# A change to a kernel

A Trainium2 kernel in raw Bass. Each change is traced through the code before it is run; then its result is given, and at the end why.

## The kernel

This version passes the check below. Parts that the changes do not touch are left out, as marked.

~~~python
import concourse.bass as bass
from concourse import mybir
from contextlib import ExitStack, contextmanager
FP32 = mybir.dt.float32
FP32R = mybir.dt.float32r
BF16 = mybir.dt.bfloat16
INT32 = mybir.dt.int32
UINT32 = mybir.dt.uint32
ALU = mybir.AluOpType
ACT = mybir.ActivationFunctionType
AX = mybir.AxisListType
C = 128
IMAGES, N = 16, 256
TOKENS = IMAGES * N
TILES = TOKENS // 128
H, D = 8, 16
# ... lines 17 to 21 left out
E2, K2 = 16, 2
# ... lines 23 to 28 left out
S2, S3 = slot_tiles(E2, K2), slot_tiles(E3, K3)
# ... lines 30 to 33 left out
        def sb(n, shape, dt=FP32):
            return ctx.enter_context(nc.sbuf_tensor(f"{name}_{n}", shape, dt))
# ... lines 36 to 51 left out
def spatial_gate(nc, x, x_in, w, xf, tokens, consts, ps):
    with stage(nc, "gate") as (sb, sem):
# ... lines 54 to 59 left out
        prob = sb("prob", [128, 2, 2, N])
        weighted = sb("weighted", [128, 2, 2, N])
# ... lines 62 to 83 left out
        prob_ready = sem("prob_ready")
# ... lines 85 to 97 left out
        tokens_ready = sem("tokens_ready")
        chained = sem("chained")
        with nc.Block() as block:
            @block.tensor
            def _(pe):
# ... lines 103 to 114 left out
                for m in range(IMAGES // 2):
                    pe.wait_ge(xn_ready, 2 * m + 2)
                    if m >= 2:
                        pe.wait_ge(prob_ready, m - 1)
# ... lines 119 to 136 left out
                def turn_out(m):
                    pe.wait_ge(out_ready, m + 1)
                    if m >= 2:
                        pe.wait_ge(tokens_ready, m - 1)
# ... lines 141 to 158 left out
            def _(act):
                act.wait_ge(var_ready, 1)
                nc.scalar.activation(square, dev, ACT.Sqrt).then_inc(std_ready, 1)
                for m in range(IMAGES // 2):
# ... lines 163 to 165 left out
                    for a in range(2):
                        b = 2 * m + a
                        last = nc.scalar.activation(prob[:, m % 2, a, :], ps[:, 1 + m % 2, a * N:(a + 1) * N], ACT.Exp,
                                                    bias=peak[:, b:b + 1], accum_out=total[:, b:b + 1])
                    last.then_inc(prob_ready, 1)
# ... lines 171 to 182 left out
                for m in range(IMAGES // 2 + 2):
# ... lines 184 to 189 left out
                    if m >= 2:
                        act.wait_ge(out_turned, m - 1)
                        nc.scalar.activation(tokens[:, 4 * m - 8:4 * m - 4, :].rearrange("p a c -> p (a c)"),
                                             ps[:, 5 + m % 2, :], ACT.Copy).then_inc(tokens_ready, 1)
            @block.gpsimd
            def _(pool):
                for m in range(IMAGES // 2):
                    pool.wait_ge(prob_ready, m + 1)
                    if m >= 2:
                        pool.wait_ge(pooled_part, m - 1)
                    nc.gpsimd.tensor_tensor(weighted[:, m % 2], prob[:, m % 2], xn[:, 2 * m:2 * m + 2, :],
# ... lines 201 to 210 left out
            def _(dve):
# ... lines 212 to 247 left out
                for m in range(IMAGES // 2 + 2):
# ... lines 249 to 253 left out
                    if m >= 2:
                        dve.wait_ge(weighted_ready, m - 1)
                        nc.vector.tensor_reduce(out=pooled[:, 2 * m - 4:2 * m - 2], in_=weighted[:, (m - 2) % 2],
                                                axis=AX.X, op=ALU.add).then_inc(pooled_part, 1)
                dve.wait_ge(prob_ready, IMAGES // 2)
# ... lines 259 to 296 left out
def attend(nc, xf, tokens, rows, weights, consts, q_bias, key_scales, v_bias, o_bias, pick, window_mask, gate, logits,
# ... lines 298 to 302 left out
    LAG = 5
    COUNT = 2 * IMAGES
    SLOTS = 4 * COUNT
    SCORE, KEY_SCORE, PROJECT, HEADS, TURN, MISC = 0, 2, 4, 5, 6, 7
    with stage(nc, "attend") as (sb, sem):
        query = sb("query", [128, 3, N])
        key = sb("key", [128, 3, 2, N])
# ... lines 310 to 317 stand in the diff
        normedT = sb("normedT", [128, 2, 128])
        stats = sb("stats", [128, 2, 2, 6])
# ... lines 320 to 328 left out
        odd_ready = sem("odd_ready")
        v_projected = sem("v_projected")
        vaug_ready = sem("vaug_ready")
# ... lines 332 to 336 left out
        maxT_ready = sem("maxT_ready")
        key_scored = sem("key_scored")
        prob_ready = sem("prob_ready")
        causal_kept = sem("causal_kept")
        masked = sem("masked")
        weighted = sem("weighted")
# ... lines 343 to 346 left out
        normed_turned = sem("normed_turned")
        normedT_ready = sem("normedT_ready")
        out_projected = sem("out_projected")
        tokens_ready = sem("tokens_ready")
# ... lines 351 to 358 left out
        logits_taken = sem("logits_taken")
        def runs(n):
            return 0 <= n < COUNT
        def windowed(n):
# ... lines 363 to 371 stand in the diff
            @block.gpsimd
            def _(pool):
                nc.gpsimd.memset(parts[:].bitcast(FP32), 0.0).then_inc(zeros_set, 1)
                nc.gpsimd.memset(vaug[:], 0.0).then_inc(zeros_set, 1)
                pool.wait_ge(zeros_set, 2)
                nc.gpsimd.memset(vaug[:, :, :, :, :, 16:17], 1.0).then_inc(zeros_set, 1)
# ... lines 378 to 381 left out
                                            o_bias[:, None, :].to_broadcast([128, 8, C]), ALU.add)\
                        .then_inc(bias_added, 1)
# ... lines 384 to 390 stand in the diff
                        .then_inc(causal_kept, 1)
                    pool.wait_ge(causal_kept, k + 1)
# ... lines 393 to 395 left out
                def normalise_rows(n):
# ... lines 397 to 402 left out
                    for a in range(2):
                        t = 2 * image(n) + a
# ... lines 405 to 414 stand in the diff
                def project(n):
                    if n >= 1:
                        pe.wait_ge(query_ready, n)
# ... lines 418 to 423 stand in the diff
                        mm = nc.tensor.matmul(ps[:, PROJECT, i * N:(i + 1) * N], weights[windowed(n)]["qk"][:, i, :],
# ... lines 425 to 434 stand in the diff
                    mm.then_inc(v_projected, 1)
                def score_pairs(s):
                    t = s - LAG
                    first, second = [], []
                    if s < SLOTS:
# ... lines 440 to 442 left out
                            pe.wait_ge(even_ready, n + 1)
                        if m == 2:
# ... lines 445 to 455 stand in the diff
                        rows = slice(32 * groups[i], 32 * groups[i] + 32)
                        a, from_, width, at = piece
                        return nc.tensor.matmul(ps[:, SCORE + i, at:at + width], query[rows, n % 3, a * 128:(a + 1) * 128],
                                                key[rows, n % 3, odd, from_:from_ + width], start=not windowed(n),
                                                stop=not windowed(n) or a == 1)
                    def less_maximum(i, block):
                        n, m = t // 4, t % 4
                        groups, odd = tiles(m)
                        rows = slice(32 * groups[i], 32 * groups[i] + 32)
                        b, from_, width, at = block
                        nc.tensor.matmul(ps[:, KEY_SCORE + i, at:at + width], pick[rows, odd, :],
                                         maxT[rows, n % 2, from_:from_ + width], start=True, stop=False)
                    def by_key(i, block):
                        n, m = t // 4, t % 4
                        groups, odd = tiles(m)
                        rows = slice(32 * groups[i], 32 * groups[i] + 32)
                        b, from_, width, at = block
                        return nc.tensor.matmul(ps[:, KEY_SCORE + i, at:at + width],
# ... lines 474 to 491 stand in the diff
                        pe.wait_ge(max_ready, s)
                    for i in range(2):
                        for c in range(0, 128, columns):
                            nc.tensor.matmul(ps[c:c + columns, SCORE + i, 0:384], window_mask[:, 0:128][:, c:c + columns],
# ... lines 496 to 502 stand in the diff
                def weigh(n, g):
                    if g == 0:
                        pe.wait_ge(vaug_ready, n + 1)
                        if n >= 1:
                            pe.wait_ge(heads_ready, n)
                    if windowed(n):
                        pe.wait_ge(masked, 4 * (n - IMAGES) + 2 * g + 2)
                    else:
                        pe.wait_ge(prob_ready, 4 * n + 2 * g + 2)
# ... lines 512 to 519 stand in the diff
                    pe.wait_ge(heads_ready, n + 1)
                    if n >= 1:
                        pe.wait_ge(normedT_ready, n)
                    if n >= 3:
                        pe.wait_ge(rowsT_ready, n - 2)
                    for g in range(2):
                        for a in range(2):
                            mm = nc.tensor.transpose(ps[:, TURN, (2 * g + a) * 128:(2 * g + a + 1) * 128],
                                                     heads[:, g, a, :], ident)
                    mm.then_inc(heads_turned, 1)
                def turn_normed(n):
# ... lines 531 to 533 left out
                    mm.then_inc(normed_turned, 1)
                def project_out(n):
                    pe.wait_ge(normedT_ready, n + 1)
                    pe.wait_ge(odd_ready, min(n + 5, COUNT))
# ... lines 538 to 544 stand in the diff
                    pe.wait_ge(rows_ready, n + 1)
                    pe.wait_ge(normed_ready, min(2 * n + 6, 2 * COUNT))
                    for a in range(2):
                        mm = nc.tensor.transpose(ps[:, TURN, N + a * 128:N + (a + 1) * 128],
                                                 rows[:, 2 * image(n) + a, 0:C], ident)
                    mm.then_inc(rows_turned, 1)
# ... lines 551 to 591 stand in the diff
            def _(act):
                def take_query(n):
                    act.wait_ge(qk_projected, n + 1)
                    if n >= 3:
                        act.wait_ge(key_scored, 8 * n - 16)
                    if not windowed(n):
                        took = nc.scalar.activation(query[:, n % 3, :], ps[:, PROJECT, 0:N], ACT.Identity,
                                                    bias=q_bias[:, 0:1])
                    else:
                        took = nc.scalar.activation(query[:, n % 3, :], ps[:, PROJECT, 0:N], ACT.Copy)
                    took.then_inc(query_ready, 1)
                def take_even(n):
                    key_scale = key_scales[:, windowed(n)]
                    nc.scalar.activation(key[:, n % 3, 0, :], ps[:, PROJECT, N:2 * N], ACT.Identity,
                                         scale=key_scale[:, 0:1], bias=key_scale[:, 2:3]).then_inc(even_ready, 1)
                def take_max(n):
                    act.wait_ge(max_turned, n + 1)
                    if n >= 2:
                        act.wait_ge(key_scored, 8 * (n - 1))
# ... lines 611 to 620 stand in the diff
                    if n >= 1:
                        act.wait_ge(heads_turned, n)
                    nc.scalar.activation(heads[:].rearrange("p g a n -> p (g a n)"), ps[:, HEADS, :],
                                         ACT.Copy).then_inc(heads_ready, 1)
                def take_normed(n):
                    act.wait_ge(normed_turned, n + 1)
                    if n >= 1:
                        act.wait_ge(out_projected, n)
                    nc.scalar.activation(normedT[:].rearrange("p a n -> p (a n)"), ps[:, TURN, 0:N],
                                         ACT.Copy).then_inc(normedT_ready, 1)
                def take_rows(n):
                    act.wait_ge(rows_turned, n + 1)
                    if not windowed(n):
                        out = xf[:, n * N:(n + 1) * N]
                    else:
                        if n >= IMAGES + 2:
                            act.wait_ge(logits_done, n - IMAGES - 1)
                        out = rowsT[:, n % 2, :]
# ... lines 639 to 661 stand in the diff
                    dve.wait_ge(even_ready, n + 1)
                    key_scale = key_scales[:, windowed(n)]
                    nc.vector.tensor_scalar(key[:, n % 3, 1, :], ps[:, PROJECT, N:2 * N], key_scale[:, 1:2],
# ... lines 665 to 677 stand in the diff
                            last = nc.vector.tensor_tensor(
                                out, got, v_bias[:].rearrange("p (r g d) -> p g r d", g=2, d=D), ALU.add)
                    last.then_inc(vaug_ready, 1)
                def maximum(s):
                    (r, _), odd = tiles(s % 4)
                    dve.wait_ge(scored, 2 * s + 2)
                    width = 192 if windowed(s // 4) else 256
                    last = nc.vector.tensor_reduce(out=negmax[:, s // 4 % 2, :, r:r + 2, odd].rearrange("p a r -> p r a"),
                                                   in_=ps[:, SCORE:SCORE + 2, 0:2 * width].rearrange(
# ... lines 687 to 701 left out
                def normalise(n):
                    dve.wait_ge(heads_turned, n + 1)
                    turned = ps[:, TURN, :].rearrange("p (g a r d) -> p g a r d", g=2, a=2, r=4)
                    nc.vector.reciprocal(recip[:], turned[:, :, :, :, 16].rearrange("p g a r -> p (g a r)"))\
                        .then_inc(recip_ready, 1)
                    dve.wait_ge(recip_ready, n + 1)
                    if n >= 1:
                        dve.wait_ge(normed_turned, n)
                    for a in range(2):
                        nc.vector.tensor_tensor(
                            normed[:, a].rearrange("p (r g d) -> p g r d", g=2, d=D), turned[:, :, a, :, 0:16],
                            recip[:].rearrange("p (g a r) -> p g a r", g=2, a=2)[:, :, a, :, None]
                            .to_broadcast([128, 2, 4, 16]), ALU.mult).then_inc(normed_ready, 1)
                def add_out(n):
                    dve.wait_ge(out_projected, n + 1)
# ... lines 717 to 723 stand in the diff
                    for a in range(2):
                        last = nc.vector.bn_stats(stats[:, n % 2, a, :], tokens[:, 2 * image(n) + a, :])
                    last.then_inc(stats_ready, 1)
                    dve.wait_ge(stats_ready, n + 1)
                    if n >= 2:
                        dve.wait_ge(rows_ready, n - 1)
                    for a in range(2):
                        last = nc.vector.bn_aggr(spread[:, n % 2, a, :], stats[:, n % 2, a, :])
                    last.then_inc(spread_ready, 1)
                def take_logits(n):
# ... lines 734 to 762 stand in the diff
              "linear": None}[mode]
    blocks = {"softmax": [(0, 0, 256, 0), (1, 0, 256, 256)], "window": [(0, 0, 192, 0), (1, 128, 128, 192)],
              "linear": [(0, 0, 256, 0), (1, 128, 128, 256)]}[mode]
    WIDE = sum(m for _, _, m, _ in blocks)
    ROOM = 384 if mode == "window" else WIDE
    LAG = 6
    with stage(nc, mode) as (sb, sem):
# ... lines 770 to 774 left out
        vaug = sb("vaug", [128, 2, 2, H, 32])
        prob = sb("prob", [128, H, ROOM])
# ... lines 777 to 779 left out
        normedT = sb("normedT", [128, 2, 128])
# ... lines 781 to 793 left out
        vaug_ready = sem("vaug_ready")
# ... lines 795 to 801 left out
        maxT_ready = sem("maxT_ready")
        key_scored = sem("key_scored")
        prob_ready = sem("prob_ready")
        causal_kept = sem("causal_kept")
        masked = sem("masked")
        weighted = sem("weighted")
# ... lines 808 to 811 left out
        normed_turned = sem("normed_turned")
        normedT_ready = sem("normedT_ready")
        out_projected = sem("out_projected")
        tokens_ready = sem("tokens_ready")
        SCORE, KEY_SCORE, HEADS, MISC = 2, 4, 6, 7
        VALUES, OUTPUT = (MISC, MISC) if softmax else (2, 3)
# ... lines 818 to 831 left out
        AT = {
            "softmax": {
                "project": 1, "high": 1, "low": 2, "spread": (4, 5, 5, 7), "queries": (4, 6), "keys": (5, 7),
                "project_v": 0, "values": 0, "weigh": (3, 7), "take_heads": 6, "turn_heads": 2, "normalise": 2,
                "turn_normed": 4, "take_normed": 5, "project_out": 7, "add_out": 7,
            },
            "window": {
                "project": 1, "high": 1, "low": 2, "spread": (4, 5, 6, 7), "queries": (4, 6), "keys": (5, 7),
                "project_v": 0, "values": 1, "weigh": (3, 7), "take_heads": 7, "turn_heads": 2, "normalise": 3,
                "turn_normed": 5, "take_normed": 5, "project_out": 7, "add_out": 7,
            },
            "linear": {
                "project": 1, "high": 0, "low": 2, "spread": (4, 5, 6, 7), "queries": (4, 6), "keys": (5, 7),
                "project_v": 0, "values": 0, "weigh": (3, 6), "take_heads": 7, "turn_heads": 1, "normalise": 1,
                "turn_normed": 5, "take_normed": 5, "project_out": 7, "add_out": 7,
            },
        }[mode]
        def runs(n):
            return not isinstance(n, int) or 0 <= n < IMAGES
        def after(n, images):
            return not isinstance(n, int) or n >= images
        def lagging(n, u, k):
            return (n, u, k - LAG) if k >= LAG else (n - 1, 1 - u, k + H - LAG)
        with nc.Block() as block:
            @block.gpsimd
            def _(pool):
                if softmax:
                    nc.gpsimd.memset(parts[:].bitcast(FP32), 0.0).then_inc(zeros_set, 1)
                nc.gpsimd.memset(vaug[:], 0.0).then_inc(zeros_set, 1)
                pool.wait_ge(zeros_set, 2 if softmax else 1)
                nc.gpsimd.memset(vaug[:, :, :, :, 16:17], 1.0).then_inc(zeros_set, 1)
# ... lines 863 to 867 left out
                def keep_window(n, u, k):
                    pool.wait_ge(prob_ready, 8 * n + k + 1)
                    both = prob[:, k - 1:k + 1, :].rearrange("p h (b n) -> p h b n", b=2)
                    causal, window = both[:, :, :, 0:128], both[:, :, :, 64:192]
# ... lines 872 to 882 left out
                if mode == "window":
                    nc.gpsimd.memset(prob[:, :, WIDE:], 0.0).then_inc(zeros_set, 1)
# ... lines 885 to 899 left out
            def _(pe):
# ... lines 901 to 924 left out
                def project_v(n, u):
                    pe.wait_ge(xs_ready[u], 8 * n + 16 - 8 * u)
                    if softmax and after(n, 2):
                        pe.wait_ge(tokens_ready, n - 1)
                    if after(n, 1):
                        pe.wait_ge(vaug_ready, n)
                    for a in range(2):
                        mm = nc.tensor.matmul(ps[:, VALUES, a * 128:(a + 1) * 128], xs[:, u, a * 128:(a + 1) * 128],
                                              w["v"][:], start=True, stop=True)
                    mm.then_inc(v_projected, 1)
# ... lines 935 to 938 left out
                def score(n, u, k):
                    stacks(n, k)
                    if k == 3 and after(n, 1):
                        pe.wait_ge(maxT_ready, 2 * n)
                    if k == 7:
                        pe.wait_ge(maxT_ready, 2 * n + 1)
# ... lines 945 to 953 left out
                    for a, first, m, at in pieces:
# ... lines 955 to 967 left out
                def key_score(n, u, k):
                    stacks(n, k)
                    if softmax and k % 4 == 0:
                        pe.wait_ge(maxT_ready, 2 * n + k // 4 + 1)
                    if after(n, 1) or k >= 2:
                        pe.wait_ge(prob_ready, 8 * n + k - 1)
                    rows = slice(64 * (k % 2), 64 * (k % 2) + 64)
                    q, key = stack[rows, u, k // 2, :], stack[rows, u, 4 + k // 2, :]
                    bank = ps[:, KEY_SCORE + k % 2, :]
                    for b, first, m, at in blocks:
# ... lines 978 to 984 left out
                def weigh(n, u, g):
                    if g == 0:
                        pe.wait_ge(vaug_ready, n + 1)
# ... lines 988 to 991 left out
                    else:
                        pe.wait_ge(prob_ready, 8 * n + 4 * g + 4)
# ... lines 994 to 998 left out
                    for b, first, m, at, start, stop in products:
                        for h in range(4):
                            c = g * N + first
                            mm = nc.tensor.matmul(ps[32 * h:32 * h + 32, HEADS, c:c + m],
                                                  vaug[:, u, b, 4 * g + h, :],
                                                  prob[:, 4 * g + h, at:at + m], start=start, stop=stop,
                                                  skip_group_check=mode == "window")
                    mm.then_inc(weighted, 1)
                def turn_heads(n):
                    pe.wait_ge(heads_ready, n + 1)
                    if softmax:
                        pe.wait_ge(vaug_ready, IMAGES if isinstance(n, int) and n == IMAGES - 1 else n + 2)
                        if after(n, 1):
                            pe.wait_ge(tokens_ready, n)
                    elif after(n, 1):
                        pe.wait_ge(normedT_ready, n)
                    for g in range(2):
                        for a in range(2):
                            mm = nc.tensor.transpose(ps[:, MISC, (2 * g + a) * 128:(2 * g + a + 1) * 128],
                                                     heads[:, g, a, :], ident[:])
                    mm.then_inc(heads_turned, 1)
                def turn_normed(n):
                    pe.wait_ge(normed_ready, 2 * n + 2)
                    for a in range(2):
                        mm = nc.tensor.transpose(ps[:, MISC, a * 128:(a + 1) * 128],
                                                 normed[:, a].rearrange("p g h d -> p (g h d)"), ident[:])
                    mm.then_inc(normed_turned, 1)
                def project_out(n):
                    pe.wait_ge(normedT_ready, n + 1)
                    if not softmax and after(n, 1):
                        pe.wait_ge(tokens_ready, n)
                    for a in range(2):
                        mm = nc.tensor.matmul(ps[:, OUTPUT, a * 128:(a + 1) * 128], normedT[:, a, :], w["o"][:],
                                              start=True, stop=True)
                    mm.then_inc(out_projected, 1)
# ... lines 1034 to 1036 left out
                def step(n, u):
                    for k in range(H):
# ... lines 1039 to 1042 left out
                        if k == AT["project_v"] and runs(n - 1):
                            project_v(n - 1, 1 - u)
# ... lines 1045 to 1048 left out
                        if k == AT["turn_heads"] and runs(n - 2):
# ... lines 1050 to 1067 left out
            def _(act):
# ... lines 1069 to 1093 left out
                def take_max(n, g):
                    act.wait_ge(max_turned, 2 * n + g + 1)
                    if after(n, 1):
                        act.wait_ge(key_scored, 8 * n + 4 * g - 4)
                    nc.scalar.activation(maxT[:, g, :], ps[:, SCORE + max_bank[g], 0:N],
                                         ACT.Copy).then_inc(maxT_ready, 1)
                def exponential(n, u, k):
                    act.wait_ge(key_scored, 8 * n + k + 1)
                    if after(n, 1):
                        act.wait_ge(weighted, 2 * n + k // 4 - 1)
                    nc.scalar.activation(prob[:, k, 0:WIDE], ps[:, KEY_SCORE + k % 2, 0:WIDE],
                                         ACT.Exp).then_inc(prob_ready, 1)
                def take_heads(n):
                    act.wait_ge(weighted, 2 * n + 2)
                    if after(n, 1):
                        act.wait_ge(heads_turned, n)
                    nc.scalar.activation(heads[:].rearrange("p g a n -> p (g a n)"), ps[:, HEADS, :],
                                         ACT.Copy).then_inc(heads_ready, 1)
                def take_normed(n):
                    act.wait_ge(normed_turned, n + 1)
                    if after(n, 1):
                        act.wait_ge(out_projected, n)
# ... lines 1116 to 1143 left out
            def _(dve):
# ... lines 1145 to 1171 left out
                def take_values(n, u):
# ... lines 1173 to 1175 left out
                    if after(n, 2):
                        dve.wait_ge(weighted, 2 * n - 2)
                    for a in range(2):
                        out = vaug[:, u, a, :, 0:16]
                        got = ps[:, VALUES, a * 128:(a + 1) * 128].rearrange("p (h d) -> p h d", d=D)
# ... lines 1181 to 1185 left out
                    last.then_inc(vaug_ready, 1)
# ... lines 1187 to 1199 left out
                def split_max(n, g):
# ... lines 1201 to 1205 left out
                    both = negmax[:, g, :, None, :].to_broadcast([128, 2, 2, 4])
                    high_part, low_part = parts[:, g, :, :, 0:4], parts[:, g, :, :, 4:8]
                    if mode == "softmax":
                        nc.vector.tensor_copy(high_part, both).then_inc(high_max, 1)
# ... lines 1210 to 1212 left out
                    else:
                        nc.vector.tensor_scalar(high_part, both, -1.0, None, ALU.mult).then_inc(high_max, 1)
# ... lines 1215 to 1220 left out
                def causal(n, u, k):
                    dve.wait_ge(key_scored, 8 * n + k + 1)
                    if after(n, 1):
                        dve.wait_ge(weighted, 2 * n + k // 4 - 1)
                    nc.vector.tensor_tensor(prob[:, k, :], ps[:, KEY_SCORE + k % 2, 0:WIDE],
                                            mask["keep"][:], ALU.mult).then_inc(prob_ready, 1)
                def normalise(n):
                    dve.wait_ge(heads_turned, n + 1)
                    turned = ps[:, MISC, :].rearrange("p (g a h d) -> p g a h d", g=2, a=2, h=4)
                    for g in range(2):
                        nc.vector.reciprocal(recip[:, g], turned[:, g, :, :, 16]).then_inc(recip_ready, 1)
                    dve.wait_ge(recip_ready, 2 * n + 2)
                    if after(n, 1):
                        dve.wait_ge(normed_turned, n)
                    for a in range(2):
                        nc.vector.tensor_tensor(
                            normed[:, a], turned[:, :, a, :, 0:16],
                            recip[:, :, a, :, None].to_broadcast([128, 2, 4, 16]), ALU.mult).then_inc(normed_ready, 1)
                def add_out(n):
                    dve.wait_ge(out_projected, n + 1)
                    if o_bias is not None and not after(n, 1):
                        dve.wait_ge(bias_added, TILES // 8)
                    at = tokens[:, bass.ds(2 * n, 2), :]
                    nc.vector.tensor_tensor(at, at, ps[:, OUTPUT, 0:N].rearrange("p (a c) -> p a c", a=2),
                                            ALU.add).then_inc(tokens_ready, 1)
# ... lines 1246 to 1273 left out
def layer_norm(nc, name, tokens, normed, xf, ident, ps, gate=None):
    CHUNK = 8 if gate is None else 4
    CHUNKS = TILES // CHUNK
    with stage(nc, name) as (sb, sem):
# ... lines 1278 to 1288 left out
        with nc.Block() as block:
            @block.vector
            def _(dve):
# ... lines 1292 to 1316 left out
                def normalise(c):
                    dve.wait_ge(scale_ready, c + 1)
                    for t in range(c * CHUNK, (c + 1) * CHUNK, 2):
                        last = nc.vector.tensor_scalar(normed[:, t, :], tokens[:, t, :], mean[:, t:t + 1],
                                                       rstd[:, t:t + 1], ALU.subtract, ALU.mult)
                    last.then_inc(dve_normed, 1)
# ... lines 1323 to 1392 left out
def route(nc, name, experts, taken, tiles, given, bias, consts, normed, slots, position, tile_expert, weight, counts,
          tile_choice, ps, beside=None):
    with stage(nc, name) as (sb, sem):
        wide = [128, TILES, experts]
# ... lines 1397 to 1409 left out
        width = slots.shape[1]
# ... lines 1411 to 1423 left out
        with nc.Block() as block:
# ... lines 1425 to 1428 left out
                nc.tensor.matmul(ps[:, 0, 0:TILES * experts], consts["before"][:], flat, start=True,
                                 stop=True).then_inc(counted, 1)
# ... lines 1431 to 1445 left out
            def _(sp):
                sp.wait_ge(zero_set, 2 if width > C else 1)
# ... lines 1448 to 1465 left out
            def _(dve):
                link = link_on(dve, chained)
                got = ps[:, 7, 0:TILES * experts].rearrange("p (t e) -> p t e", e=experts)
# ... lines 1469 to 1565 left out
        at = s * 128 if isinstance(s, int) else sp.snap(s * 128)
# ... lines 1567 to 1596 left out
        mm = nc.tensor.matmul(ps[:, bank + r % 2, c * 128:(c + 1) * 128], own[:, r % ring, c * 128:(c + 1) * 128],
                              xT[:, r % 4, :], start=True, stop=True)
    mm.then_inc(up_done, 1)
def expert_sums(nc, slots, tile_expert, w1T, partial, consts, ps):
    with stage(nc, "sums") as (sb, sem):
# ... lines 1602 to 1608 left out
        TURN, UP = 0, 2
# ... lines 1610 to 1658 left out
def mix_means(nc, partial, tile_choice, w2, inverse, weight, tokens, consts, ps):
    PARTS = TILES * E2 // 128
    PER = 128 // E2
    with stage(nc, "mix") as (sb, sem):
# ... lines 1663 to 1674 left out
        with nc.Block() as block:
# ... lines 1676 to 1715 left out
            def _(dve):
# ... lines 1717 to 1729 left out
                dve.wait_ge(product_done, E2)
# ... lines 1731 to 1743 left out
def expert_outputs(nc, slots, outputs, tile_expert, experts, b1_rows, consts, ps):
    with stage(nc, "expert") as (sb, sem):
# ... lines 1746 to 1750 left out
        before = sb("before", [128, 2, F])
# ... lines 1752 to 1760 left out
        TURN, UP, DOWN, BIAS = 0, 2, 4, 6
# ... lines 1762 to 1897 left out
def build(nc, a, out):
    with ExitStack() as ctx:
        def sb(name, shape, dt=FP32, into=ctx):
            return into.enter_context(nc.sbuf_tensor(name, shape, dt))
        def sem(name):
            return ctx.enter_context(nc.semaphore(name))
        ps = ctx.enter_context(nc.psum_tensor("ps", [128, 8, 512], FP32))
# ... lines 1905 to 1909 left out
        consts, at = {}, 0
        for k, width in CONSTS.items():
# ... lines 1912 to 1938 left out
        slots = nc.dram_tensor("slots", (S2 * 128, C), FP32, kind="Internal").ap()
# ... lines 1940 to 1951 left out
        with ExitStack() as prep:
# ... lines 1953 to 1965 left out
            with nc.Block() as block:
# ... lines 1967 to 1997 left out
                def _(pe):
# ... lines 1999 to 2005 left out
                    nc.tensor.transpose(ps[:, 3, 0:E2], raw_gate[:], consts["ident"][0:E2, 0:E2]).then_inc(turned, 1)
# ... lines 2007 to 2087 left out
def constants():
# ... lines 2089 to 2091 left out
    by_query = [row + 128 * i - column for i in range(2)]
    by_key = [column - (row + 128 * i) for i in range(2)]
    def blocks(first, second):
# ... lines 2095 to 2138 left out
~~~

## The check

Each version is built for the chip and then run in the instruction-level simulator with its race detector on. The run must end, and the outputs must be finite and agree with the reference within bounds. A version can fail by a data race, a semaphore race, a deadlock, NaN or inf, wrong values, a read of memory that it has not written, or a refusal by the build. The simulator fills memory that was never written with NaN and refuses most reads of bytes that still belong to an earlier tile.

## Change 1, to the kernel above

~~~diff
--- before.py
+++ after.py
@@ -310,8 +310,8 @@
         negmax = sb("negmax", [128, 2, 2, 4, 2])
         parts = sb("parts", [128, 2, 128], FP32R)
         maxT = sb("maxT", [128, 2, N], FP32R)
-        vaug = sb("vaug", [128, 2, 2, 2, 4, 32])
-        prob = sb("prob", [128, 4, 2 * 512])
+        vaug = sb("vaug", [128, 3, 2, 2, 4, 32])
+        prob = sb("prob", [128, 2, 4, 2 * 512])
         heads = sb("heads", [128, 2, 2, 128])
         recip = sb("recip", [128, 16])
         normed = sb("normed", [128, 2, 128])
@@ -363,9 +363,9 @@
             return n >= IMAGES
         def image(n):
             return n % IMAGES
-        def of_pair(m, in_window):
-            room = 384 if in_window else 512
-            return prob[:, m, 0:2 * room].rearrange("p (h n) -> p h n", h=2)
+        def of_pair(n, m):
+            room = 384 if windowed(n) else 512
+            return prob[:, n % 2, m, 0:2 * room].rearrange("p (h n) -> p h n", h=2)
         def tiles(m):
             return (2 * (m % 2), 2 * (m % 2) + 1), m // 2
         with nc.Block() as block:
@@ -384,7 +384,7 @@
                 def keep_window(t):
                     k = t - 4 * IMAGES
                     pool.wait_ge(prob_ready, t + 1)
-                    both = prob[:, t % 4, 0:768].rearrange("p (h b n) -> p h b n", h=2, b=2)
+                    both = prob[:, t // 4 % 2, t % 4, 0:768].rearrange("p (h b n) -> p h b n", h=2, b=2)
                     causal, recent = both[:, :, :, 0:128], both[:, :, :, 64:192]
                     nc.gpsimd.affine_select(out=causal, in_=causal, pattern=[[0, 2], [0, 2], [1, 128]], base=0,
                                             channel_multiplier=-1, compare_op=ALU.is_ge, fill=0.0)\
@@ -405,10 +405,10 @@
                         last = nc.gpsimd.tensor_scalar(rows[:, t, 0:C], tokens[:, t, :], spread[:, n % 2, a, 0:1],
                                                        rstd[:, n % 2, a:a + 1], ALU.subtract, ALU.mult)
                     last.then_inc(rows_ready, 1)
-                for s in range(4 * (COUNT + 6)):
+                for s in range(4 * (COUNT + 7)):
                     if 4 * IMAGES <= s - LAG < SLOTS:
                         keep_window(s - LAG)
-                    if s % 4 == 1 and runs(s // 4 - 4):
+                    if s % 4 == 3 and runs(s // 4 - 4):
                         normalise_rows(s // 4 - 4)
             @block.tensor
             def _(pe):
@@ -418,6 +418,7 @@
                         pe.wait_ge(odd_ready, n)
                     if windowed(n):
                         pe.wait_ge(rowsT_ready, n - IMAGES + 1)
+                        pe.wait_ge(vaug_ready, n)
                     if n >= 5:
                         pe.wait_ge(tokens_ready, n - 4)
                     for i in range(2):
@@ -425,10 +426,11 @@
                                               xf[:, image(n) * N:(image(n) + 1) * N], start=True, stop=True)
                     mm.then_inc(qk_projected, 1)
                 def project_v(n):
-                    if n >= 1:
-                        pe.wait_ge(maxT_ready, n)
+                    pe.wait_ge(odd_ready, n + 1)
+                    if n >= 5:
+                        pe.wait_ge(tokens_ready, n - 4)
                     for a in range(2):
-                        mm = nc.tensor.matmul(ps[:, MISC, a * 128:(a + 1) * 128],
+                        mm = nc.tensor.matmul(ps[:, PROJECT, a * 128:(a + 1) * 128],
                                               xf[:, image(n) * N + a * 128:image(n) * N + (a + 1) * 128],
                                               weights[windowed(n)]["v"][:],
                                               start=True, stop=True)
@@ -445,11 +447,6 @@
                             pe.wait_ge(odd_ready, n + 1)
                         if s >= 1 and not windowed(n):
                             pe.wait_ge(max_ready, s)
-                    if t >= 0:
-                        if t % 4 == 0:
-                            pe.wait_ge(maxT_ready, t // 4 + 1)
-                        if t >= 1:
-                            pe.wait_ge(prob_ready, t)
                     def by_query(i, piece):
                         n, m = s // 4, s % 4
                         groups, odd = tiles(m)
@@ -474,18 +471,23 @@
                                                 key[rows, n % 3, odd, b * 128:(b + 1) * 128],
                                                 query[rows, n % 3, from_:from_ + width], start=False, stop=True)
                     pieces, blocks = PIECES[windowed(s // 4)], BLOCKS[windowed(t // 4)]
-                    for r in range(2):
-                        if t >= 0:
+                    if s < SLOTS:
+                        for piece in pieces:
                             for i in range(2):
-                                less_maximum(i, blocks[r])
-                        for i in range(2):
-                            if s < SLOTS:
-                                mm = by_query(i, pieces[r])
-                                if r == 1:
+                                mm = by_query(i, piece)
+                                if piece == pieces[1]:
                                     mm.then_inc(scored, 1)
-                            if t >= 0:
-                                mm = by_key(i, blocks[r])
-                                if r == 1:
+                    if t >= 0:
+                        if t % 4 == 0:
+                            pe.wait_ge(maxT_ready, t // 4 + 1)
+                        if t >= 1:
+                            pe.wait_ge(prob_ready, t)
+                        for block in blocks:
+                            for i in range(2):
+                                less_maximum(i, block)
+                            for i in range(2):
+                                mm = by_key(i, block)
+                                if block == blocks[1]:
                                     mm.then_inc(key_scored, 1)
                 def mask_scores(s, columns):
                     if s >= 1:
@@ -496,7 +498,8 @@
                                              window_mask[:, 128:512], start=True, stop=False)
                 def turn_max(n):
                     pe.wait_ge(parts_ready, n + 1)
-                    pe.wait_ge(vaug_ready, n + 1)
+                    if n - 6 >= IMAGES:
+                        pe.wait_ge(logits_taken, n - 5 - IMAGES)
                     for a in range(2):
                         mm = nc.tensor.transpose(ps[:, MISC, a * 128:(a + 1) * 128], parts[:, a].bitcast(FP32), ident)
                     mm.then_inc(max_turned, 1)
@@ -512,8 +515,8 @@
                     for b, from_, width, at in BLOCKS[windowed(n)]:
                         for r in range(4):
                             c = g * N + from_
-                            mm = nc.tensor.matmul(ps[32 * r:32 * r + 32, HEADS, c:c + width], vaug[:, n % 2, b, g, r, :],
-                                                  of_pair(2 * g + r // 2, windowed(n))[:, r % 2, at:at + width], start=b == 0,
+                            mm = nc.tensor.matmul(ps[32 * r:32 * r + 32, HEADS, c:c + width], vaug[:, n % 3, b, g, r, :],
+                                                  of_pair(n, 2 * g + r // 2)[:, r % 2, at:at + width], start=b == 0,
                                                   stop=b == 1, skip_group_check=windowed(n))
                     mm.then_inc(weighted, 1)
                 def turn_heads(n):
@@ -538,7 +541,7 @@
                     if n >= 1:
                         pe.wait_ge(tokens_ready, n)
                     for a in range(2):
-                        mm = nc.tensor.matmul(ps[:, PROJECT, a * 128:(a + 1) * 128], normedT[:, a, :],
+                        mm = nc.tensor.matmul(ps[:, PROJECT, N + a * 128:N + (a + 1) * 128], normedT[:, a, :],
                                               weights[windowed(n)]["o"][:], start=True, stop=True)
                     mm.then_inc(out_projected, 1)
                 def turn_rows(n):
@@ -551,41 +554,41 @@
                 def gate_logits(n):
                     k = n - IMAGES
                     pe.wait_ge(rowsT_ready, n + 1)
-                    pe.wait_ge(maxT_ready, min(n + 5, COUNT))
+                    pe.wait_ge(maxT_ready, min(n + 6, COUNT))
                     if k >= 1:
                         pe.wait_ge(logits_taken, k)
                     for a in range(2):
-                        mm = nc.tensor.matmul(ps[:, MISC, N + a * E2:N + (a + 1) * E2],
+                        mm = nc.tensor.matmul(ps[:, MISC, a * E2:(a + 1) * E2],
                                               rowsT[:, k % 2, a * 128:(a + 1) * 128], gate[:, :], start=True,
                                               stop=True)
                     mm.then_inc(logits_done, 1)
                 project(0)
-                for s in range(4 * (COUNT + 6)):
+                for s in range(4 * (COUNT + 7)):
                     n, j = s // 4, s % 4
                     if s < SLOTS + LAG:
                         score_pairs(s)
                     if j == 0:
                         if runs(n - 1):
                             turn_max(n - 1)
+                        if runs(n):
+                            project_v(n)
+                        if runs(n - 4):
+                            project_out(n - 4)
+                        if runs(n - 3):
+                            turn_heads(n - 3)
+                    if j == 1 and runs(n - 2):
+                        weigh(n - 2, 0)
+                    if j == 2:
                         if runs(n + 1):
                             project(n + 1)
+                        if runs(n - 6) and windowed(n - 6):
+                            gate_logits(n - 6)
                         if runs(n - 5):
                             turn_rows(n - 5)
                         if runs(n - 3):
                             turn_normed(n - 3)
-                    if j == 1 and runs(n - 2):
+                    if j == 3 and runs(n - 2):
                         weigh(n - 2, 1)
-                    if j == 2:
-                        if runs(n):
-                            project_v(n)
-                        if runs(n - 5) and windowed(n - 5):
-                            gate_logits(n - 5)
-                        if runs(n - 3):
-                            project_out(n - 3)
-                        if runs(n - 2):
-                            turn_heads(n - 2)
-                    if j == 3 and runs(n - 1):
-                        weigh(n - 1, 0)
                     if s + 1 < SLOTS and windowed((s + 1) // 4):
                         mask_scores(s + 1, 32 if j % 2 else 128)
             @block.scalar
@@ -611,10 +614,10 @@
                     nc.scalar.activation(maxT[:, n % 2, :], ps[:, MISC, 0:N], ACT.Copy).then_inc(maxT_ready, 1)
                 def exponential(t):
                     act.wait_ge(key_scored, 2 * t + 2)
-                    if t >= 4:
-                        act.wait_ge(weighted, 2 * (t // 4 - 1) + t % 4 // 2 + 1)
+                    if t >= 8:
+                        act.wait_ge(weighted, 2 * (t // 4 - 2) + t % 4 // 2 + 1)
                     wide = WIDE[windowed(t // 4)]
-                    nc.scalar.activation(of_pair(t % 4, windowed(t // 4))[:, :, 0:wide], ps[:, KEY_SCORE:KEY_SCORE + 2, 0:wide],
+                    nc.scalar.activation(of_pair(t // 4, t % 4)[:, :, 0:wide], ps[:, KEY_SCORE:KEY_SCORE + 2, 0:wide],
                                          ACT.Exp).then_inc(prob_ready, 1)
                 def take_heads(n):
                     act.wait_ge(weighted, 2 * n + 2)
@@ -639,23 +642,22 @@
                     nc.scalar.activation(out, ps[:, TURN, N:2 * N], ACT.Copy).then_inc(rowsT_ready, 1)
                 take_query(0)
                 take_even(0)
-                for s in range(4 * (COUNT + 6)):
+                for s in range(4 * (COUNT + 7)):
                     n, j = s // 4, s % 4
-                    if j == 1:
+                    if j == 0 and runs(n - 3):
+                        take_heads(n - 3)
+                    if j == 3 and runs(n + 1):
+                        take_query(n + 1)
+                        take_even(n + 1)
+                    if 0 <= s - LAG < SLOTS:
+                        exponential(s - LAG)
+                    if j == 0 and runs(n - 1):
+                        take_max(n - 1)
+                    if j == 3:
+                        if runs(n - 5):
+                            take_rows(n - 5)
                         if runs(n - 3):
                             take_normed(n - 3)
-                        if runs(n - 5):
-                            take_rows(n - 5)
-                    if j == 2 and runs(n - 2):
-                        take_heads(n - 2)
-                    if 0 <= s - LAG < SLOTS:
-                        exponential(s - LAG)
-                    if j == 0:
-                        if runs(n - 1):
-                            take_max(n - 1)
-                        if runs(n + 1):
-                            take_query(n + 1)
-                            take_even(n + 1)
             @block.vector
             def _(dve):
                 def take_odd(n):
@@ -665,13 +667,15 @@
                                             key_scale[:, 3:4], ALU.mult, ALU.add).then_inc(odd_ready, 1)
                 def take_values(n):
                     dve.wait_ge(v_projected, n + 1)
+                    if n >= 4:
+                        dve.wait_ge(out_projected, n - 3)
                     if n == 0:
                         dve.wait_ge(zeros_set, 3)
-                    if n >= 2:
-                        dve.wait_ge(weighted, 2 * n - 2)
+                    if n >= 3:
+                        dve.wait_ge(weighted, 2 * n - 4)
                     for a in range(2):
-                        out = vaug[:, n % 2, a, :, :, 0:16]
-                        got = ps[:, MISC, a * 128:(a + 1) * 128].rearrange("p (r g d) -> p g r d", g=2, d=D)
+                        out = vaug[:, n % 3, a, :, :, 0:16]
+                        got = ps[:, PROJECT, a * 128:(a + 1) * 128].rearrange("p (r g d) -> p g r d", g=2, d=D)
                         if windowed(n):
                             last = nc.vector.tensor_copy(out, got)
                         else:
@@ -717,7 +721,7 @@
                     if n == 0:
                         dve.wait_ge(bias_added, TILES // 8)
                     at = tokens[:, 2 * image(n):2 * image(n) + 2, :]
-                    nc.vector.tensor_tensor(at, at, ps[:, PROJECT, 0:N].rearrange("p (a c) -> p a c", a=2),
+                    nc.vector.tensor_tensor(at, at, ps[:, PROJECT, N:2 * N].rearrange("p (a c) -> p a c", a=2),
                                             ALU.add).then_inc(tokens_ready, 1)
                 def measure_rows(n):
                     dve.wait_ge(tokens_ready, n + 1)
@@ -734,29 +738,29 @@
                     k = n - IMAGES
                     dve.wait_ge(logits_done, k + 1)
                     nc.vector.tensor_copy(logits[:, 2 * k:2 * k + 2, :],
-                                          ps[:, MISC, N:N + 2 * E2].rearrange("p (a e) -> p a e", a=2))\
+                                          ps[:, MISC, 0:2 * E2].rearrange("p (a e) -> p a e", a=2))\
                         .then_inc(logits_taken, 1)
                 take_odd(0)
-                for s in range(4 * (COUNT + 6)):
+                for s in range(4 * (COUNT + 7)):
                     n, j = s // 4, s % 4
                     if s < SLOTS:
                         maximum(s)
                         if j == 3:
                             split_max(n)
-                    if j == 0 and runs(n - 4):
-                        measure_rows(n - 4)
-                    if j == 1 and runs(n + 1):
-                        take_odd(n + 1)
-                    if j == 2:
-                        if runs(n - 5) and windowed(n - 5):
-                            take_logits(n - 5)
+                    if j == 0:
                         if runs(n):
                             take_values(n)
-                        if runs(n - 3):
-                            add_out(n - 3)
+                        if runs(n - 4):
+                            add_out(n - 4)
+                    if j == 1 and runs(n - 3):
+                        normalise(n - 3)
+                    if j == 2 and runs(n - 4):
+                        measure_rows(n - 4)
                     if j == 3:
-                        if runs(n - 2):
-                            normalise(n - 2)
+                        if runs(n + 1):
+                            take_odd(n + 1)
+                        if runs(n - 6) and windowed(n - 6):
+                            take_logits(n - 6)
 def attention(nc, mode, src, tokens, w, ident, q_bias, v_bias, o_bias, spread_rows, pick, mask, ps):
     softmax = mode != "linear"
     pieces = {"softmax": [(0, 0, 256, 0), (1, 0, 256, 256)], "window": [(0, 0, 128, 0), (1, 64, 192, 128)],
~~~

### Trace

1. Hunks in order.
 - Allocations: `vaug` gets 3 slots, `prob` gets 2 (4 KB × 4 becomes 32 KB per partition).
 - `of_pair` and `keep_window` index `prob` by image parity.
 - Pool: trip count 4*(COUNT+7), `normalise_rows` moves to s%4==3.
 - `project`: new wait `vaug_ready, n` when windowed.
 - `project_v`: moves from MISC to PROJECT 0:256, waits `odd_ready`, `tokens_ready`.
 - `score_pairs`: query products first, then the `maxT_ready`/`prob_ready` waits and key products.
 - `turn_max`: `vaug_ready` wait replaced by `logits_taken`.
 - `weigh`: new rings. `project_out`: PROJECT 256:512. `gate_logits`: MISC 0:32, `maxT_ready` n+6.
 - PE, ACT and DVE loops are rescheduled. `exponential` waits two images back, `take_values` waits `out_projected` and a ring of 3, and `add_out` and `take_logits` read the new columns.

2. `prob` ring. `exponential(t)`, t=4k+m, waits `weighted >= 2(k-2)+m//2+1`. That is `weigh(k-2, m//2)`, the last reader of pair m in slot k%2. For k=2, m=0 it needs 1: `weigh(0,0)` at PE slot 9, while exponential(8) is at ACT slot 13. In the window layout the pool touches columns 320:384 of each head, which `Exp` does not write for windows. Images 14 and 15 filled all 1024 columns of both slots, so those bytes are finite and written.

3. `vaug` ring. `take_values(n)` waits `weighted, 2*n - 4`, meaning both halves of `weigh(n-3)`. `weigh(n-3,1)` is at PE slot 4n-1, ahead of slot 4n. The memsets cover all of `vaug[:]`, third slot included, and n=0 waits `zeros_set, 3`.

4. Bank PROJECT. Is `take_query(n)` finished before `project_v(n)` overwrites 0:256? `odd_ready, n+1` follows `even_ready`, which follows `take_query` on the FIFO ACT queue. Next, `project_out(n-4)` writes 256:512 of the same bank while DVE could read 0:256. `dve.wait_ge(out_projected, n - 3)` holds the read back. Before `project_v(n)`, `tokens_ready, n-4` covers `add_out(n-5)`.

5. `project(n+1)` at slot 4n+2 overwrites what `take_values(n)` reads. When not windowed there is no `vaug_ready` wait. The `score_pairs(4n+2)` wait `max_ready, 4n+2` means maximum(4n+1), which stands after `take_values(n)` and its increment in DVE order, and DVE is strict FIFO. At n=15 `project(16)` has the explicit wait for 16. `tokens_ready, n-3` covers `add_out(n-4)`.

6. Bank MISC. `turn_max(n)` lost `vaug_ready`, but values have left MISC. Is `take_max(n-1)` done? `score_pairs(4n+1)` waited `maxT_ready, n`. `gate_logits(n-6)` waits `maxT_ready, n`, the latest `take_max`. `turn_max(22)` waits `logits_taken, 1`, and `gate_logits(16)` was at slot 90, before 92. This bank is ordered.

7. Deadlock walk, middle trip n.
 - PE slot 4n needs `even_ready n+1` (ACT slot 4n-1), exponential(4n-6) (slot 4n-1), split_max(n-1) and take_logits(n-7) (DVE 4n-1), take_normed(n-4) (ACT 4n-1), and take_heads(n-3), which is first at ACT 4n and needs only `weigh(n-3,1)` at PE 4n-1.
 - DVE 4n+1 `normalise(n-3)` needs `turn_heads(n-3)` at PE 4n.
 - PE 4n+2 `turn_rows(n-5)` needs `normed_ready` 2n-4, which is DVE 4n+1, and `rows_ready` from Pool slot 4n-1.
 - ACT 4n+3 `take_query(n+1)` needs `project(n+1)` at PE 4n+2.
 
 Each wait points to earlier work. In the tail, n=37 serves `gate_logits(31)` and the loops reach n=38. No cycle appears.

8. Bank TURN. PE at j==2 issues `turn_rows(n-5)` into TURN 256:512, then `turn_normed(n-3)` into TURN 0:256. ACT formerly ran `take_normed(n-3)` and then `take_rows(n-5)`, so the `normed_turned` wait also held back the rows read. Now `take_rows` comes first and waits `rows_turned, n+1`, not `normed_turned`. Can ACT read TURN while PE writes `turn_normed`? The PSUM rule concerns bank × quadrant, disjoint columns included.

9. In the steady state, ACT slot 4n+3 runs `exponential(4n-2)` before `take_rows(n-5)`. It waits `key_scored, 2(4n-2)+2`, incremented by `score_pairs(4n+3)`, which PE issues after `turn_normed(n-3)`. The Trainium skill's TensorE page says matmuls start and complete in program order, so the read is ordered. At n=5 and n=20 this holds, and at n=32 (s=131, t=126) it still does.

10. In the tail, n=33: s=135, and `0 <= s - LAG < SLOTS` is 130 < 128, false. `take_query(34)` is not run either. The last ACT wait on PE before it is in slot 132 (exponential(127), take_heads(30)), since `take_max` stops at n=32. At slot 135 ACT meets `take_rows(28)`: `rows_turned, 29` and `logits_done, 11`. The latter is `gate_logits(26)`, from PE slot 130. Neither follows `turn_normed(30)`.

11. On PE at slot 134: `turn_rows(28)` waits `normed_ready, min(62, 64)` = 62. `turn_normed(30)` needs `normed` of image 30, which the same 62 supplies, so it follows immediately. (Its body lies in the left-out lines; its increment `normed_turned` is printed, its bank is TURN since `take_normed` reads `ps[:, TURN, 0:N]`.) ACT wakes on `rows_turned` 29 and reads `ps[:, TURN, N:2*N]` while two transposes write the same bank on all quadrants. The skill's PSUM page calls this PSUM_COLLISION, whatever the columns. n=34 repeats it with `take_rows(29)` against `turn_normed(31)`. At n=35 no `turn_normed` runs.

12. Does another line order it? `turn_heads(31)`'s `rowsT_ready, 29` protects a later write only. Nothing orders `turn_normed(30)` with `take_rows(28)`.

13. Remaining places. `turn_heads(n-3)` waits `rowsT_ready, n-5`, covering `take_rows(n-6)`, the last one issued. The rowsT ring: `take_rows(n-5)` waits `logits_done` n-22, which is `gate_logits(n-7)`, the slot's prior reader. `scored` and `key_scored` still rise by 2 per slot, as the piece tuples differ. Space grows by 18 KB; the total cannot be formed from the printed lines.

14. The dataflow, rings and progress appear sound, so values and termination should be fine. The one fault found is the unordered PE write and ACT read of bank TURN once the exponentials run out (n=33 and 34), caused by the swap of `take_rows` and `take_normed`. The forecast is a data race of the PSUM bank kind.

Verdict before the run: it fails with a data race (chance of passing: 14 in 100).

### Result

The version failed with a data race.

~~~text
PsumBankConflict: PSUM bank conflict (core 0): Activation READ(ps) and the earlier PE WRITE(ps) both use PSUM bank 6, partitions 0-31, and nothing orders them: the earlier instruction is PE instruction #2958 and engine Activation is only synchronized with PE instructions through #2956.
Prior Instruction I-5050 :  PE Matmult out=[dt.float32@ps_set+3200:[[4096, 128], [1, 128]]] in=[dt.float32@const_all_set:[[1033, 128], [1, 128]], dt.float32@attend_normed_set+128:[[256, 128], [1, 128]]] start_tensor_calc=True stop_tensor_calc=True is_transpose=True tile_size=(128, 128) tile_position=(0, 0)  update:S[attend_normed_turned]++1
Current Instruction I-5958 : ACT Activation wait:S[attend_logits_done]>=11 out=[dt.float32@attend_rowsT_set:[[512, 128], [1, 256]]] in=[dt.float32@ps_set+3328:[[4096, 128], [1, 256]], 0, 1, 0] func=ActivationFunctionType.Copy  update:S[attend_rowsT_ready]++1
~~~

## Trying a fix

Steps 10 and 11 found it. PE #2958, updating attend_normed_turned at offset 3200, is the second transpose of `turn_normed(30)`; the read at 3328 waiting `logits_done` 11 is `take_rows(28)`. Both are in bank 6, TURN. Activation is ordered through #2956, the end of `turn_rows(28)`.

~~~diff
--- before.py
+++ after.py
@@ -655,8 +655,8 @@
                         take_max(n - 1)
                     if j == 3:
+                        if runs(n - 3):
+                            take_normed(n - 3)
                         if runs(n - 5):
                             take_rows(n - 5)
-                        if runs(n - 3):
-                            take_normed(n - 3)
             @block.vector
             def _(dve):
~~~

With `take_normed(n-3)` first, its `normed_turned` wait precedes the rows read at n=33 and n=34. `turn_normed` needs no `take_rows` result of its own trip, so no cycle arises. Next bank writes stay guarded: `turn_heads` waits `rowsT_ready`, and `gate_logits(29)` and `gate_logits(30)` wait for earlier rows before the last `turn_rows`. Counts and space do not change. A fault in left-out lines or later in the kernel remains the risk. Chance of passing: 88 in 100.

The patched version passed the check.

The pass confirms that restoring this order on ACT closes the pair in the simulator; the patched version was not run on a chip. The patch cures the fault at n=33 and n=34 alike. It takes back one swap of the change, so the rows copy can no longer start before the normed copy of its slot. The new rings, bank moves and other slots stay. No other printed place needs the same repair.

## Why change 1 failed

The rule is in the skill's PSUM page: two engines may not use one bank and quadrant at the same time, even at disjoint columns. Before the change, `take_normed(n - 3)` ran ahead of `take_rows(n - 5)`, and its `normed_turned` wait gave the order. By that page a run on a chip could go wrong: an overlap raises PSUM_COLLISION and can return wrong read data (not run).

The trace in hindsight. The forecast was right. Steps 8 to 11 decided it: step 8 saw the swap, step 9 found what orders the pair while exponentials run, step 10 found where that stops, and step 11 named the pair.

One detail of step 7 is false: it says that `take_heads(n-3)` needs only `weigh(n-3,1)`, but the printed `take_heads` also waits `heads_turned`, from `turn_heads(n-4)` at PE slot 4n-4. That is earlier work, so the walk still finds no cycle. Step 11 rested on the left-out body of `turn_normed` and inferred its bank, which the message confirms. Step 2's account of what `Exp` leaves unwritten also depends on widths that are not printed.

The message bears out step 12's answer that nothing else orders them. The pass of the patched version supports the steps that found the rings, MISC, PROJECT and the deadlock walk sound in the simulator.

To carry over. When a change reorders two readers of different halves of one PSUM bank, check that each read is still ordered against the other half's writer, by its own wait, by a wait ahead of it on its queue, or by a wait of the writer for the read. Repeat the check in the tail, where interleaved work that supplied the order may have run out.
